# Start-up of the first chunk: its embedding rows handled in two halves, clock-raising matmuls on the tensor engine, and later loading and summing of the FFN weights

A Trainium2 kernel in raw Bass, reviewed for correctness before it was run.

## The reference

~~~python
import numpy as np
import jax
import jax.numpy as jnp
def _softmax(x, axis=-1):
    return jax.nn.softmax(x, axis=axis)
def _gelu(x):
    return jax.nn.gelu(x, approximate=True)
def _silu(x):
    return jax.nn.silu(x)
def _sigmoid(x):
    return jax.nn.sigmoid(x)
def _layernorm(x, axis=-1, eps=1e-05):
    m = jnp.mean(x, axis=axis, keepdims=True)
    v = jnp.var(x, axis=axis, keepdims=True)
    return (x - m) / jnp.sqrt(v + eps)
def _scatter_add(tgt, idx, src, axis=0):
    return tgt.at[idx].add(src)
def _segment_sum(src, seg, n):
    return jax.ops.segment_sum(src, seg, n)
kernel_name = 'mk_lm_tower_d1_tok_ids768_r4_d6cb73'
def setup_inputs(seed: int=0):
    np.random.seed(seed)
    _w = jnp.asarray
    def _rec_inputs():
        import jax
        import jax.numpy as jnp
        _rk = jax.random.key(seed)
        x = jax.random.randint(jax.random.fold_in(_rk, 1), (16, 128), 0, 31921, jnp.int32)
        return x
    x = _rec_inputs()
    def _L0_tok_setup():
        import jax, jax.numpy as jnp
        import numpy as np
        B, L, V, D_MODEL = (1, 512, 8000, 192)
        N_LAYER, D_STATE, EXPAND, D_CONV = (2, 16, 2, 4)
        D_INNER = EXPAND * D_MODEL
        DT_RANK = -(-D_MODEL // D_STATE)
        EPS = 1e-05
        def _rmsnorm(x, w):
            return x * jax.lax.rsqrt(jnp.mean(x * x, axis=-1, keepdims=True) + EPS) * w
        def _selective_scan(u, delta, A, Bm, Cm, D):
            deltaA = jnp.exp(delta[..., None] * A)
            dBu = delta[..., None] * Bm[:, :, None, :] * u[..., None]
            def comb(c1, c2):
                a1, b1 = c1
                a2, b2 = c2
                return (a2 * a1, a2 * b1 + b2)
            _, h = jax.lax.associative_scan(comb, (deltaA, dBu), axis=1)
            y = jnp.einsum('bldn,bln->bld', h, Cm)
            return y + u * D
        def _mamba_block(x, in_proj_w, conv_w, conv_b, x_proj_w, dt_proj_w, dt_proj_b, A_log, D, out_proj_w):
            xz = x @ in_proj_w
            xr, res = jnp.split(xz, 2, axis=-1)
            xc = jax.lax.conv_general_dilated(jnp.swapaxes(xr, 1, 2), conv_w, (1,), [(D_CONV - 1, 0)], feature_group_count=D_INNER, dimension_numbers=('NCH', 'OIH', 'NCH'))
            xr = jax.nn.silu(jnp.swapaxes(xc + conv_b[:, None], 1, 2))
            A = -jnp.exp(A_log)
            x_dbl = xr @ x_proj_w
            dt, Bm, Cm = jnp.split(x_dbl, [DT_RANK, DT_RANK + D_STATE], axis=-1)
            delta = jax.nn.softplus(dt @ dt_proj_w + dt_proj_b)
            y = _selective_scan(xr, delta, A, Bm, Cm, D)
            return y * jax.nn.silu(res) @ out_proj_w
        key = jax.random.key(seed)
        ks = jax.random.split(key, 12)
        s = 0.02
        inp = {'input_ids': jax.random.randint(ks[0], (B, L), 0, V), 'emb': jax.random.normal(ks[1], (V, D_MODEL), jnp.float32) * s, 'norm_w': jnp.ones((N_LAYER, D_MODEL), jnp.float32), 'in_proj_w': jax.random.normal(ks[2], (N_LAYER, D_MODEL, 2 * D_INNER), jnp.float32) * s, 'conv_w': jax.random.normal(ks[3], (N_LAYER, D_INNER, 1, D_CONV), jnp.float32) * s, 'conv_b': jnp.zeros((N_LAYER, D_INNER), jnp.float32), 'x_proj_w': jax.random.normal(ks[4], (N_LAYER, D_INNER, DT_RANK + 2 * D_STATE), jnp.float32) * s, 'dt_proj_w': jax.random.normal(ks[5], (N_LAYER, DT_RANK, D_INNER), jnp.float32) * s, 'dt_proj_b': jax.random.normal(ks[6], (N_LAYER, D_INNER), jnp.float32) * s, 'A_log': jnp.tile(jnp.log(jnp.arange(1, D_STATE + 1, dtype=jnp.float32)), (N_LAYER, D_INNER, 1)), 'D': jnp.ones((N_LAYER, D_INNER), jnp.float32), 'out_proj_w': jax.random.normal(ks[7], (N_LAYER, D_INNER, D_MODEL), jnp.float32) * s}
        return inp
    _L0_tok_all = _L0_tok_setup()
    _L0_tok_in = {k: v for k, v in _L0_tok_all.items() if k in ('emb', 'norm_w', 'in_proj_w', 'conv_w', 'conv_b', 'x_proj_w', 'dt_proj_w', 'dt_proj_b', 'A_log', 'D', 'out_proj_w')}
    del _L0_tok_all
    def _L0_attn_setup():
        import jax, jax.numpy as jnp
        import numpy as np
        import math
        DIM = 192
        NUM_HEADS = 12
        HEAD_DIM = DIM // NUM_HEADS
        ORDER = 2
        SCALE = HEAD_DIM ** (-0.5)
        key = jax.random.key(seed)
        ks = jax.random.split(key, 5)
        B, N, C = (8, 256, DIM)
        x = jax.random.normal(ks[0], (B, N, C), dtype=jnp.float32)
        w_qkv = jax.random.normal(ks[1], (C, 3 * C), dtype=jnp.float32) * C ** (-0.5)
        w_proj = jax.random.normal(ks[2], (C, C), dtype=jnp.float32) * C ** (-0.5)
        b_proj = jax.random.normal(ks[3], (C,), dtype=jnp.float32) * 0.02
        return {'x': x, 'w_qkv': w_qkv, 'w_proj': w_proj, 'b_proj': b_proj}
    _L0_attn_all = _L0_attn_setup()
    _L0_attn_in = {k: v for k, v in _L0_attn_all.items() if k in ('w_qkv', 'w_proj', 'b_proj')}
    del _L0_attn_all
    def _L0_ffn_setup():
        import jax, jax.numpy as jnp
        import numpy as np
        EPS_NORM = 1e-06
        EPS_Q = 1e-05
        def rmsnorm(x, g):
            return x * jax.lax.rsqrt(jnp.mean(x * x, axis=-1, keepdims=True) + EPS_NORM) * g
        def activation_quant(x):
            scale = 127.0 / jnp.maximum(jnp.max(jnp.abs(x), axis=-1, keepdims=True), EPS_Q)
            return jnp.clip(jnp.round(x * scale), -128, 127) / scale
        def weight_quant(w):
            scale = 1.0 / jnp.maximum(jnp.mean(jnp.abs(w)), EPS_Q)
            return jnp.clip(jnp.round(w * scale), -1, 1) / scale
        def bitlinear(x, w, g):
            x_norm = rmsnorm(x, g)
            x_q = x_norm + jax.lax.stop_gradient(activation_quant(x_norm) - x_norm)
            w_q = w + jax.lax.stop_gradient(weight_quant(w) - w)
            return jnp.einsum('bsd,od->bso', x_q, w_q)
        key = jax.random.key(seed)
        k1, k2, k3 = jax.random.split(key, 3)
        B, S, D, H = (8, 1024, 192, 512)
        x = jax.random.normal(k1, (B, S, D), dtype=jnp.float32)
        w_in = jax.random.normal(k2, (2 * H, D), dtype=jnp.float32) * 0.002
        w_out = jax.random.normal(k3, (D, H), dtype=jnp.float32) * 0.002
        g_in = jnp.ones((D,), dtype=jnp.float32)
        g_out = jnp.ones((H,), dtype=jnp.float32)
        return {'x': x, 'w_in': w_in, 'g_in': g_in, 'w_out': w_out, 'g_out': g_out}
    _L0_ffn_all = _L0_ffn_setup()
    _L0_ffn_in = {k: v for k, v in _L0_ffn_all.items() if k in ('w_in', 'g_in', 'w_out', 'g_out')}
    del _L0_ffn_all
    return {'x': x, 'L0_tok_emb': _L0_tok_in['emb'], 'L0_tok_norm_w': _L0_tok_in['norm_w'], 'L0_tok_in_proj_w': _L0_tok_in['in_proj_w'], 'L0_tok_conv_w': _L0_tok_in['conv_w'], 'L0_tok_conv_b': _L0_tok_in['conv_b'], 'L0_tok_x_proj_w': _L0_tok_in['x_proj_w'], 'L0_tok_dt_proj_w': _L0_tok_in['dt_proj_w'], 'L0_tok_dt_proj_b': _L0_tok_in['dt_proj_b'], 'L0_tok_A_log': _L0_tok_in['A_log'], 'L0_tok_D': _L0_tok_in['D'], 'L0_tok_out_proj_w': _L0_tok_in['out_proj_w'], 'L0_attn_w_qkv': _L0_attn_in['w_qkv'], 'L0_attn_w_proj': _L0_attn_in['w_proj'], 'L0_attn_b_proj': _L0_attn_in['b_proj'], 'L0_ffn_w_in': _L0_ffn_in['w_in'], 'L0_ffn_g_in': _L0_ffn_in['g_in'], 'L0_ffn_w_out': _L0_ffn_in['w_out'], 'L0_ffn_g_out': _L0_ffn_in['g_out']}
def reference(x, L0_tok_emb, L0_tok_norm_w, L0_tok_in_proj_w, L0_tok_conv_w, L0_tok_conv_b, L0_tok_x_proj_w, L0_tok_dt_proj_w, L0_tok_dt_proj_b, L0_tok_A_log, L0_tok_D, L0_tok_out_proj_w, L0_attn_w_qkv, L0_attn_w_proj, L0_attn_b_proj, L0_ffn_w_in, L0_ffn_g_in, L0_ffn_w_out, L0_ffn_g_out):
    import jax
    import jax.numpy as jnp
    def _L0_tok_ref(input_ids, emb, norm_w, in_proj_w, conv_w, conv_b, x_proj_w, dt_proj_w, dt_proj_b, A_log, D, out_proj_w):
        import jax, jax.numpy as jnp
        import numpy as np
        B, L, V, D_MODEL = (1, 512, 8000, 192)
        N_LAYER, D_STATE, EXPAND, D_CONV = (2, 16, 2, 4)
        D_INNER = EXPAND * D_MODEL
        DT_RANK = -(-D_MODEL // D_STATE)
        EPS = 1e-05
        def _rmsnorm(x, w):
            return x * jax.lax.rsqrt(jnp.mean(x * x, axis=-1, keepdims=True) + EPS) * w
        def _selective_scan(u, delta, A, Bm, Cm, D):
            deltaA = jnp.exp(delta[..., None] * A)
            dBu = delta[..., None] * Bm[:, :, None, :] * u[..., None]
            def comb(c1, c2):
                a1, b1 = c1
                a2, b2 = c2
                return (a2 * a1, a2 * b1 + b2)
            _, h = jax.lax.associative_scan(comb, (deltaA, dBu), axis=1)
            y = jnp.einsum('bldn,bln->bld', h, Cm)
            return y + u * D
        def _mamba_block(x, in_proj_w, conv_w, conv_b, x_proj_w, dt_proj_w, dt_proj_b, A_log, D, out_proj_w):
            xz = x @ in_proj_w
            xr, res = jnp.split(xz, 2, axis=-1)
            xc = jax.lax.conv_general_dilated(jnp.swapaxes(xr, 1, 2), conv_w, (1,), [(D_CONV - 1, 0)], feature_group_count=D_INNER, dimension_numbers=('NCH', 'OIH', 'NCH'))
            xr = jax.nn.silu(jnp.swapaxes(xc + conv_b[:, None], 1, 2))
            A = -jnp.exp(A_log)
            x_dbl = xr @ x_proj_w
            dt, Bm, Cm = jnp.split(x_dbl, [DT_RANK, DT_RANK + D_STATE], axis=-1)
            delta = jax.nn.softplus(dt @ dt_proj_w + dt_proj_b)
            y = _selective_scan(xr, delta, A, Bm, Cm, D)
            return y * jax.nn.silu(res) @ out_proj_w
        x = emb[input_ids]
        for i in range(N_LAYER):
            x = x + _mamba_block(_rmsnorm(x, norm_w[i]), in_proj_w[i], conv_w[i], conv_b[i], x_proj_w[i], dt_proj_w[i], dt_proj_b[i], A_log[i], D[i], out_proj_w[i])
        return x
    def _L0_attn_ref(x, w_qkv, w_proj, b_proj):
        import jax, jax.numpy as jnp
        import numpy as np
        import math
        DIM = 192
        NUM_HEADS = 12
        HEAD_DIM = DIM // NUM_HEADS
        ORDER = 2
        SCALE = HEAD_DIM ** (-0.5)
        B, N, C = x.shape
        H, Dh = (NUM_HEADS, HEAD_DIM)
        qkv = (x @ w_qkv).reshape(B, N, 3, H, Dh)
        qkv = jnp.transpose(qkv, (2, 0, 3, 1, 4))
        q, k, v = (qkv[0], qkv[1], qkv[2])
        q = q * SCALE
        qk = jnp.einsum('bhnd,bhmd->bhnm', q, k)
        attn = jnp.ones_like(qk)
        x_power = qk
        for i in range(1, ORDER + 1):
            attn = attn + x_power / math.factorial(i)
            if i < ORDER:
                x_power = x_power * qk
        attn = jax.nn.relu(attn)
        attn = attn / jnp.sum(attn, axis=-1, keepdims=True)
        out = jnp.einsum('bhnm,bhmd->bhnd', attn, v)
        out = jnp.transpose(out, (0, 2, 1, 3)).reshape(B, N, C)
        return out @ w_proj + b_proj
    def _L0_ffn_ref(x, w_in, g_in, w_out, g_out):
        import jax, jax.numpy as jnp
        import numpy as np
        EPS_NORM = 1e-06
        EPS_Q = 1e-05
        def rmsnorm(x, g):
            return x * jax.lax.rsqrt(jnp.mean(x * x, axis=-1, keepdims=True) + EPS_NORM) * g
        def activation_quant(x):
            scale = 127.0 / jnp.maximum(jnp.max(jnp.abs(x), axis=-1, keepdims=True), EPS_Q)
            return jnp.clip(jnp.round(x * scale), -128, 127) / scale
        def weight_quant(w):
            scale = 1.0 / jnp.maximum(jnp.mean(jnp.abs(w)), EPS_Q)
            return jnp.clip(jnp.round(w * scale), -1, 1) / scale
        def bitlinear(x, w, g):
            x_norm = rmsnorm(x, g)
            x_q = x_norm + jax.lax.stop_gradient(activation_quant(x_norm) - x_norm)
            w_q = w + jax.lax.stop_gradient(weight_quant(w) - w)
            return jnp.einsum('bsd,od->bso', x_q, w_q)
        h = bitlinear(x, w_in, g_in)
        up, gate = jnp.split(h, 2, axis=-1)
        y = jax.nn.silu(gate) * up
        return bitlinear(y, w_out, g_out)
    h = _L0_tok_ref(x, L0_tok_emb, L0_tok_norm_w, L0_tok_in_proj_w, L0_tok_conv_w, L0_tok_conv_b, L0_tok_x_proj_w, L0_tok_dt_proj_w, L0_tok_dt_proj_b, L0_tok_A_log, L0_tok_D, L0_tok_out_proj_w)
    h = h + _L0_attn_ref(_layernorm(h, axis=-1), L0_attn_w_qkv, L0_attn_w_proj, L0_attn_b_proj)
    h = h + _L0_ffn_ref(_layernorm(h, axis=-1), L0_ffn_w_in, L0_ffn_g_in, L0_ffn_w_out, L0_ffn_g_out)
    return h
_drawn_inputs = setup_inputs
def setup_inputs(seed=0):
    import zlib
    import numpy as np
    out = dict(_drawn_inputs(seed))
    spreads = {'L0_tok_norm_w': (1.0, 0.2),
     'L0_tok_conv_b': (0.0, 0.1),
     'L0_tok_D': (1.0, 0.2),
     'L0_ffn_g_in': (1.0, 0.6),
     'L0_ffn_g_out': (1.0, 0.6)}
    factors = {'L0_tok_conv_w': 3.271,
     'L0_tok_x_proj_w': 8.0,
     'L0_tok_dt_proj_w': 200.0,
     'L0_tok_dt_proj_b': 197.984,
     'L0_tok_A_log': 200.0,
     'L0_ffn_w_in': 6.915,
     'L0_ffn_w_out': 7.224}
    for name, (base, spread) in spreads.items():
        noise = np.random.default_rng([zlib.crc32(name.encode()), seed]).standard_normal(out[name].shape)
        drawn = base * np.exp(spread * noise) if base else spread * noise
        out[name] = jnp.asarray(drawn.astype(out[name].dtype))
    for name, factor in factors.items():
        out[name] = (out[name] * factor).astype(out[name].dtype)
    return out
~~~

## The kernel before

This version passed the check below.

Parts that the change does not touch are left out, as marked.

~~~python
from contextlib import ExitStack
import concourse.bass as bass
from concourse import mybir
ALU = mybir.AluOpType
ACT = mybir.ActivationFunctionType
AX_X = mybir.AxisListType.X
F32 = mybir.dt.float32
BF16 = mybir.dt.bfloat16
I32 = mybir.dt.int32
U32 = mybir.dt.uint32
P = 128
SEQ, LEN = 16, 128
VOCAB, D = 8000, 192
KH, KP = 2, 96
NL = 2
DI, CI = 384, 3
NS = 16
TAPS = 4
R = 12
NG, SG = 4, 4
GT = SG * LEN
B_AT, C_AT, XM = 0, 32, 125
STEP_AT = (32, 64, 96)
DT_IN, STEP_ROWS = 16, 29
HEADS, HD = 12, 16
JH, CH = 4, 3
HS = 32
F = 512
FC = F // P
EPS_RMS, EPS_LN, EPS_FFN, EPS_Q = 1e-5, 1e-5, 1e-6, 1e-5
QMAX = 127.0
RNE = 12582912.0
LOG_MAX = 88.7
UNDERFLOW = -110.0
DECAYING = NS - 1
DVE_U, PE_U, ACT_U = 15, 2, 4
EXP_LN, SILU = "natural_log_exp_and_others", "silu_and_others"
NJ = NL * NG
CHUNKS = range(NJ)
T_BANKS = ((0, 1), (4, 5), (7, 3), (5, 1), (7, 1), (7, 0), (1, 1), (4, 5))
IN_BANKS = ((1, 0, 2, 3, 6, 7), (5, 4, 0, 3, 6, 1), (6, 3, 5, 0, 7, 2), (4, 1, 1, 3, 0, 7), (1, 2, 7, 4, 6, 0), (3,
    2, 6, 4, 0, 5), (2, 1, 4, 7, 1, 0), (5, 2, 3, 7, 5, 3))
XP_BANKS = (2, 1, 7, 7, 4, 5, 5, 6)
S_BANKS = ((7, 0, 5), (7, 2, 4), (0, 5, 6), (6, 3, 5), (5, 0, 7), (2, 0, 7), (4, 2, 6), (3, 1, 4))
B_BANKS = (1, 0, 4, 3, 3, 1, 4, 5)
G_BANKS = (6, 3, 1, 6, 0, 0, 1, 2)
C_BANKS = (3, 2, 0, 1, 6, 3, 0, 0)
COUNT_BANKS = (7, 3, 7, 5, 6, 4, 3, 6)
STATE_BANKS = (5, 5, 7, 2, 2, 4, 5, 5)
O_BANKS = ((4, 3), (2, 4), (5, 2), (3, 4), (5, 7), (2, 0), (1, 2), (7, 0))
WSUM_BANK = 4
TX_BANKS = ((7, 5), (6, 0), (1, 2), (4, 1))
Q_BANKS = ((5, 7), (3, 2), (2, 5), (6, 3))
K_BANKS = ((7, 6), (0, 4), (3, 7), (1, 2))
V_BANKS = ((6, 5), (3, 0), (2, 0), (5, 1))
SC_BANKS = ((1, 7, 3), (6, 0, 2), (4, 3, 7), (4, 7, 6), (2, 1, 6), (4, 3, 7), (1, 2, 6), (1, 3, 4), (5, 0, 3), (1,
    4, 6), (0, 3, 5), (2, 4, 3), (3, 2, 6), (0, 4, 3), (6, 7, 3), (3, 6, 7))
PV_BANKS = (1, 5, 3, 4, 3, 5, 5, 1, 2, 0, 7, 0, 2, 1, 0, 3)
SUM_BANKS = (1, 4, 3, 5, 3, 3, 5, 7, 1, 6, 4, 4, 6, 2, 0, 1)
TA_BANKS = (5, 5, 4, 4, 5, 7, 2, 7, 2, 3, 0, 5, 0, 1, 3, 1)
PJ_BANKS = (7, 1, 0, 1, 0, 2, 7, 0, 2, 3, 4, 2, 0, 0, 0, 3)
TI_BANKS = (6, 1, 7, 1, 3, 5, 0, 5, 5, 2, 6, 1, 1, 1, 6, 5)
TH_BANKS = (0, 1, 7, 2, 7, 5, 0, 3, 5, 3, 0, 3, 2, 2, 6, 7)
DN_BANKS = (6, 1, 1, 2, 5, 7, 0, 5, 2, 5, 0, 3, 5, 2, 6, 7)
UP_BANKS = ((5, 7), (2, 0), (6, 4), (5, 6), (2, 6), (0, 5), (4, 0), (1, 5), (6, 5), (3, 5), (6, 3), (3, 1), (6, 1),
    (2, 1), (0, 6), (6, 2))
def build(nc, ids, emb, norm_w, in_w, conv_w, conv_b, x_w, dt_w, dt_b, a_log, d_skip, out_w,
          w_qkv, w_proj, b_proj, ffn_in_t, g_in, ffn_out_t, g_out, out):
    with ExitStack() as ctx:
        def sb(name, shape, dt=F32):
            return ctx.enter_context(nc.sbuf_tensor(name, shape, dt))
        def sem(name):
            return ctx.enter_context(nc.semaphore(name))
        bank = ctx.enter_context(nc.psum_tensor("bank", [P, 8, GT], F32))
# ... lines 75 to 136 left out
        SLOT = CI * GT
        SQ = CH * JH * (P + 1)
# ... lines 139 to 165 left out
        win_f = arena[0:KP, at:at + KH * 2 * F]
        wout_f = arena[:, at + KH * 2 * F:at + KH * 2 * F + FC * D]
        bst = sb("bst", [P, SEQ, 6])
        mv = sb("mv", [P, SEQ, 2])
        rden = sb("rden", [P, 2, HEADS])
        csum = sb("csum", [P, 2, CH])
        amax1, amax2, step1, step2, deq1, deq2, ssq, ms2, ms3 = (
            sb(n, [P, SEQ]) for n in ("amax1", "amax2", "step1", "step2", "deq1", "deq2", "ssq", "ms2", "ms3"))
        most1, most2, inv1, inv2 = (sb(n, [P, SEQ, 2]) for n in ("most1", "most2", "inv1", "inv2"))
        ld_ids, ld_rate, ld_in, ld_xp, ld_out, ld_late = (
            sem(n) for n in ("ld_ids", "ld_rate", "ld_in", "ld_xp", "ld_out", "ld_late"))
        wx_ready = sem("wx_ready")
        gathered = [sem(f"gathered{g}") for g in range(NG)]
        const_ready, ident_zero, pad_ready, steps_clear, one_rows_ready, prep, rate_step = (
            sem(n) for n in ("const_ready", "ident_zero", "pad_ready", "steps_clear", "one_rows_ready", "prep", "rate_step"))
        idf_ready, idx_ready = sem("idf_ready"), sem("idx_ready")
        ms_ready, ms_raised, rstd_ready, xs_ready = (sem(n) for n in ("ms_ready", "ms_raised", "rstd_ready", "xs_ready"))
        tr_ready, xt_ready = sem("tr_ready"), sem("xt_ready")
        x_ready, z_ready, tap0, u_ready, sz_ready = (sem(n) for n in ("x_ready", "z_ready", "tap0", "u_ready", "sz_ready"))
        conv = [sem(f"conv{c}") for c in range(CI)]
        xp_ready, dbl_ready, bc_ready = sem("xp_ready"), sem("dbl_ready"), sem("bc_ready")
        s_ready, abs_done, relu_done, exp_done, u1_done, err_done, ln_done, rest_done, delta_ready, du_ready = (
            sem(n) for n in ("s_ready", "abs_done", "relu_done", "exp_done", "u1_done", "err_done", "ln_done",
                             "rest_done", "delta_ready", "du_ready"))
        short_ready, count_ready, flag_ready = sem("short_ready"), sem("count_ready"), sem("flag_ready")
# ... lines 191 to 217 left out
        IN_LOADS, XP_LOADS, OUT_LOADS, LATE_LOADS = 16 * 6, 16 * 7, 16, 16 * 8
        PREP = 7
        def seqs(ap):
            return ap.rearrange("p (s t) -> p s t", t=LEN)
        def seat(s):
# ... lines 223 to 226 left out
        def _(sp):
            sp.dma_start(idi[:, :], ids).then_inc(ld_ids, 16)
            sp.dma_start(win[:, 0, :], in_w[0, :, 0:2 * DI]).then_inc(ld_in, 16)
            sp.dma_start(win_rest[:, 0, :], in_w[0, :, 2 * DI:]).then_inc(ld_in, 16)
            sp.dma_start(xw_in[:, :, :, :], x_w).then_inc(ld_xp, 16)
            sp.wait_ge(steps_clear, 1)
            for c, at in enumerate(STEP_AT):
                cols = slice(c * P, (c + 1) * P)
                sp.dma_start(wdt[at + DT_IN:at + DT_IN + R, :, cols], dt_w.rearrange("l r n -> r l n")[:, :, cols])\
                    .then_inc(ld_xp, 16)
                sp.dma_start(wdt[at + DT_IN + R:at + STEP_ROWS, :, cols], dt_b.rearrange("(a l) n -> a l n", a=1)[:, :, cols])\
                    .then_inc(ld_xp, 16)
            sp.dma_start(wout[:, 0, :, :], out_w[0].rearrange("(c p) n -> p c n", p=P)).then_inc(ld_out, 16)
            sp.wait_ge(gathered[0], 16 * SG)
            sp.dma_start(win_f.rearrange("p (k n) -> p k n", k=KH), ffn_in_t.rearrange("(k p) n -> p k n", p=KP))\
                .then_inc(ld_f, 16)
            sp.dma_start(wout_f.rearrange("p (c n) -> p c n", c=FC), ffn_out_t.rearrange("(c p) n -> p c n", p=P))\
                .then_inc(ld_f, 16)
            sp.dma_start(win[:, 1, :], in_w[1, :, 0:2 * DI]).then_inc(ld_late, 16)
            sp.dma_start(win_rest[:, 1, :], in_w[1, :, 2 * DI:]).then_inc(ld_late, 16)
            sp.dma_start(wout[:, 1, :, :], out_w[1].rearrange("(c p) n -> p c n", p=P)).then_inc(ld_late, 16)
            sp.dma_start(wa[:, :], w_qkv[:, 0:4 * D]).then_inc(ld_late, 16)
            sp.dma_start(wb[:, :], w_qkv[:, 4 * D:]).then_inc(ld_late, 16)
            sp.dma_start(wp[0:KP, :, :], w_proj.rearrange("(k p) n -> p k n", p=KP)).then_inc(ld_late, 16)
            sp.dma_start(gout[:, :], g_out.rearrange("(a n) -> a n", a=1).broadcast_to([P, F])).then_inc(ld_gain, 16)
            for s in range(SEQ):
                sp.wait_ge(h_out, s + 1)
                sp.dma_start(out[s], h[:, s, :]).then_inc(stored, 16)
            sp.wait_ge(stored, 16 * SEQ)
        @block.scalar
        def _(act):
# ... lines 258 to 305 left out
            def exponential(j, c):
                act.wait_ge(abs_done, 3 * j + c + 1)
                nc.scalar.activation(dl[:, j % NG, c, :], dl[:, j % NG, c, :], ACT.Exp,
                                     scale=-1.0).then_inc(exp_done, 1)
            def one_plus(j, c):
                act.wait_ge(exp_done, 3 * j + c + 1)
# ... lines 312 to 320 left out
            def silu_gate_in(j, c):
                act.wait_ge(z_ready, 3 * j + (1, 3, 3)[c])
                if j >= NG:
                    act.wait_ge(gated, 3 * (j - NG) + c + 1)
                nc.scalar.activation(sz[:, j % NG, c, :], bank[:, IN_BANKS[j][CI + c], :], ACT.Silu).then_inc(sz_ready, 1)
            def take_xt(j, k):
                act.wait_ge(tr_ready, 2 * j + k + 1)
                if j >= 2:
                    for c in range(CI):
                        act.wait_ge(x_ready, 3 * (j - 2) + c + 1)
                        act.wait_ge(z_ready, 3 * (j - 2) + c + 1)
                nc.scalar.activation(xtr[:, j % 2, k, :], bank[:, T_BANKS[j][k], :], ACT.Identity,
                                     scale=nw[:, j // NG, k:k + 1]).then_inc(xt_ready, 1)
            def decays(j, c):
                act.wait_ge(delta_ready, 3 * j + c + 1)
                if j:
                    act.wait_ge(scan_done, 3 * (j - 1) + c + 1)
                act.wait_ge(scan_dve, j * DECAYING * DVE_U)
                nc.scalar.activation(seqs(da[:, c, :])[:, :, 1:], seqs(dl[:, j % NG, c, :])[:, :, 1:], ACT.Exp,
                                     scale=decay[:, j // NG, c, 0:1]).then_inc(da_ready, 1)
            def square_sums(j):
                g = j % NG
                act.wait_ge(gathered[g], 16 * SG)
                if j >= NG:
                    act.wait_ge(h_added, 2 * (j - NG) + 2)
                if j >= 2:
                    act.wait_ge(tr_ready, 2 * (j - 2) + 2)
                for i in range(SG):
                    t = g * SG + i
                    nc.scalar.activation(xsr[:, j % 2, i, :], h[:, t, :], ACT.Square,
                                         scale=D ** -0.5, accum_out=ms[:, t:t + 1]).then_inc(ms_ready, 1)
            def scale(j):
                act.wait_ge(rstd_ready, j + 1)
                for i in range(SG):
                    t = j % NG * SG + i
                    last = nc.scalar.activation(xsr[:, j % 2, i, :], h[:, t, :], ACT.Identity, scale=rstd[:, t:t + 1])
                last.then_inc(xs_ready, 1)
            def states_act(j):
                act.wait_ge(flag_ready, j + 1)
                memoryless = act.value_load(flag[0:1, j % 2:j % 2 + 1], min_val=0, max_val=1)
                with act.If(memoryless == 1):
                    act.sem_inc(scan_act, ACT_U * DECAYING)
                with act.Else():
                    for c in range(CI):
                        act.wait_ge(scan_done, 3 * j + c + 1)
                    with act.Fori(1, NS) as n:
# ... lines 367 to 369 left out
                        nc.scalar.activation(picked[:, :], ones[0:C_AT + NS, :], ACT.Identity,
                                             scale=pick[:, bass.ds(n, 1)]).then_inc(scan_act, 1)
                        for c in range(CI):
                            nc.scalar.activation(seqs(da[:, c, :])[:, :, 1:], seqs(dl[:, j % NG, c, :])[:, :, 1:],
                                                 ACT.Exp, scale=decay[:, j // NG, c, bass.ds(n, 1)]).then_inc(scan_act, 1)
            def take_x(g, k):
                if g == 0:
# ... lines 377 to 387 left out
            def take_q(g, t):
# ... lines 389 to 398 left out
                for o in range(2):
                    nc.scalar.activation(q2[g % 2][:, t, o, :], bank[0:KP, Q_BANKS[g][t], :], ACT.Identity,
                                         scale=parity[:, o:o + 1]).then_inc(q_out, 1)
            def take_k(g, t):
                if g == 0:
# ... lines 404 to 412 left out
            def square_scores(s):
# ... lines 414 to 417 left out
                for r in range(CH):
# ... lines 419 to 421 left out
                    nc.scalar.activation(sq[s % 2][:, r, :, 0:P], bank[:, SC_BANKS[s][r], :].rearrange("p (j n) -> p j n", j=JH),
                                         ACT.Square, scale=HD ** -0.5, bias=1.0).then_inc(sq_ready, 1)
            def take_v(g, b):
                if g == 0:
# ... lines 426 to 464 left out
            def silu_gate(s):
# ... lines 466 to 471 left out
                nc.scalar.activation(sg[:, s % 2, :], bank[:, UP_BANKS[s][1], :], ACT.Silu,
                                     scale=deq1[:, s:s + 1]).then_inc(sg_ready, 1)
            def square_hidden(s):
                if s == 0:
                    act.wait_ge(o_ready, 12)
                act.wait_ge(y_done, s + 1)
                act.wait_ge(ssq_ready, s)
                nc.scalar.activation(sqj, y[:, s % 2, :], ACT.Square, accum_out=ssq[:, s:s + 1]).then_inc(ssq_ready, 1)
            def take_hidden(s):
                if s == 0:
                    act.wait_ge(delta_ready, CI * NJ)
                act.wait_ge(y_turned, s + 1)
                if s >= 2:
                    act.wait_ge(dn_ready, s - 1)
                nc.scalar.activation(yt[:, s % 2, :, :], bank[:, TH_BANKS[s], :].rearrange("p (c n) -> p c n", c=FC),
                                     ACT.Identity, bias=neg_rne[:, :]).then_inc(yt_ready, 1)
            square_sums(0)
            scale(0)
            take_xt(0, 0)
            take_xt(0, 1)
            square_sums(1)
            scale(1)
            first_tap(0, 0)
            first_tap(0, 1)
            take_xt(1, 0)
            take_xt(1, 1)
            square_sums(2)
            silus()
            silu_gate_in(0, 0)
            first_tap(0, 2)
# ... lines 502 to 912 left out
            take_hidden(12)
            take_hidden(13)
            take_hidden(14)
            take_hidden(15)
        @block.tensor
        def _(pe):
            pe.wait_ge(const_ready, 7)
            pe.wait_ge(prep, PREP)
            def weight_sums():
                pe.wait_ge(wsum_ready, 2)
                nc.tensor.matmul(bank[:, WSUM_BANK, 0:2], ones[:, :], wsum[:, :], start=True, stop=True)\
                    .then_inc(wtot_ready, 1)
            def keep_clock(n, b):
                for _ in range(n):
                    nc.tensor.matmul(bank[:, b, 0:P], ident[:, :], ident[:, :], start=True, stop=True)
            def turn_in(j, k):
                pe.wait_ge(xs_ready, j + 1)
                for i in range(SG):
                    last = nc.tensor.transpose(bank[:, T_BANKS[j][k], i * LEN:(i + 1) * LEN],
                                               xsr[:, j % 2, i, k * (D - P):k * (D - P) + P], ident[:, :])
                last.then_inc(tr_ready, 1)
            def project_in(j, q):
                pe.wait_ge(xt_ready, 2 * j + 2)
                pe.wait_ge(ld_in, IN_LOADS)
                if j >= NG:
                    pe.wait_ge(ld_late, LATE_LOADS)
                for i in range(2):
                    m = 2 * q + i
                    nc.tensor.matmul(bank[:, IN_BANKS[j][m], :], win[:, j // NG, m * P:(m + 1) * P], xtr[:, j % 2, i, :],
                                     start=True, stop=False)
            def project_rest(j, q):
                pe.wait_ge(xt_ready, 2 * j + 2)
                rest = win_rest[:, j // NG, q * P:(q + 1) * P]
                nc.tensor.matmul(bank[:, IN_BANKS[j][2 * q], :], rest[64:P, :], xtr[64:P, j % 2, 1, :], start=False,
                                 stop=True).then_inc(x_ready if 2 * q < CI else z_ready, 1)
                nc.tensor.matmul(bank[:, IN_BANKS[j][2 * q + 1], :], rest[0:64, :], xtr[0:64, j % 2, 0, :], start=False,
                                 stop=True).then_inc(x_ready if 2 * q + 1 < CI else z_ready, 1)
            def project_x(j):
                pe.wait_ge(u_ready, 3 * j + 3)
# ... lines 952 to 956 left out
            def project_steps(j):
                pe.wait_ge(dbl_ready, j + 1)
                for c, at in enumerate(STEP_AT):
                    nc.tensor.matmul(bank[:, S_BANKS[j][c], :], wdt[at:at + STEP_ROWS, j // NG, c * P:(c + 1) * P],
                                     dbl[at:at + STEP_ROWS, j % 2, :], start=True, stop=True).then_inc(s_ready, 1)
            def spread_b(j):
                pe.wait_ge(dbl_ready, j + 1)
                nc.tensor.matmul(bank[:, B_BANKS[j], :], picked0[B_AT:B_AT + NS, :], dbl[B_AT:B_AT + NS, j % 2, :],
                                 start=True, stop=True).then_inc(b_ready, 1)
            def spread_cg(j):
                pe.wait_ge(dbl_ready, j + 1)
                pe.wait_ge(bc_ready, j + 1)
                nc.tensor.matmul(bank[:, C_BANKS[j], :], picked0[C_AT:C_AT + NS, :], dbl[C_AT:C_AT + NS, j % 2, :],
                                 start=True, stop=True).then_inc(c_ready, 1)
                nc.tensor.matmul(bank[:, G_BANKS[j], :], not_first[:, :], bc[:, j % 2, :],
                                 start=True, stop=True).then_inc(g_ready, 1)
            def states_pe(j):
                pe.wait_ge(flag_ready, j + 1)
# ... lines 975 to 1094 left out
            def turn_input(s):
# ... lines 1096 to 1099 left out
                last.then_inc(qx_turned, 1)
            def project_up(s, half):
                pe.wait_ge(qxt_ready, s + 1)
                for k in range(KH):
# ... lines 1104 to 1106 left out
            def turn_hidden(s):
                pe.wait_ge(y_rounded, s + 1)
                for c in range(FC):
                    last = nc.tensor.transpose(bank[:, TH_BANKS[s], c * P:(c + 1) * P], yg[:, s % SG, c * P:(c + 1) * P],
                                               ident[:, :])
                last.then_inc(y_turned, 1)
            def project_down(s):
                pe.wait_ge(yt_ready, s + 1)
                for c in range(FC):
                    last = nc.tensor.matmul(bank[:, DN_BANKS[s], 0:D], yt[:, s % 2, c, :], wq2[:, c, :],
                                            start=(c == 0), stop=(c == FC - 1))
                last.then_inc(dn_ready, 1)
            turn_in(0, 0)
            turn_in(0, 1)
            pe.wait_ge(xt_ready, 2)
            project_in(0, 0)
            project_in(0, 1)
            project_rest(0, 0)
            project_rest(0, 1)
            turn_in(1, 0)
            turn_in(1, 1)
            project_in(0, 2)
            pe.wait_ge(xt_ready, 4)
            project_in(1, 0)
            project_rest(0, 2)
            project_rest(1, 0)
# ... lines 1133 to 1737 left out
        def _(pool):
            nc.gpsimd.memset(ident[:, :], 0.0).then_inc(ident_zero, 1)
            nc.gpsimd.memset(ones[:, :], 1.0).then_inc(const_ready, 1)
            nc.gpsimd.memset(neg_half[:, :], -0.5).then_inc(const_ready, 1)
            pool.wait_ge(ident_zero, 1)
            nc.gpsimd.affine_select(out=ident[:, :], in_=ident[:, :], compare_op=ALU.not_equal, fill=1.0, base=0,
                                    pattern=[[-1, P]], channel_multiplier=1).then_inc(const_ready, 1)
            pool.wait_ge(const_ready, 3)
            nc.gpsimd.tensor_copy(ident_b[:, :], ident[:, :]).then_inc(const_ready, 1)
            pool.wait_ge(const_ready, 4)
            nc.gpsimd.tensor_copy(pick[0:C_AT, :], ident[0:C_AT, 0:NS]).then_inc(const_ready, 1)
            pool.wait_ge(const_ready, 5)
            nc.gpsimd.tensor_copy(pick[C_AT:C_AT + NS, :], ident[C_AT:C_AT + NS, C_AT:C_AT + NS]).then_inc(const_ready, 1)
            pool.wait_ge(const_ready, 6)
            nc.gpsimd.tensor_copy(picked0[:, :], pick[:, 0:1].broadcast_to([C_AT + NS, P])).then_inc(const_ready, 1)
            pool.wait_ge(const_ready, 7)
            pool.wait_ge(idx_ready, 1)
            def gather(g):
                for s in range(g * SG, (g + 1) * SG):
                    nc.gpsimd.indirect_dma_start(
                        out=h[:, s, :], out_offset=None, in_=emb,
                        in_offset=bass.IndirectOffsetOnAxis(ap=idx[:, s:s + 1], axis=0)).then_inc(gathered[g], 16)
            def root_inverse_in(j):
                pool.wait_ge(ms_raised, j + 1)
                t = slice(j % NG * SG, (j % NG + 1) * SG)
                nc.gpsimd.tensor_tensor(rstd[:, t], ms[:, t], neg_half[:, t], ALU.pow).then_inc(rstd_ready, 1)
            def rest(j, c):
                pool.wait_ge(err_done, 3 * j + c + 1)
                pool.wait_ge(relu_done, 3 * j + c + 1)
                nc.gpsimd.tensor_tensor(relu_s[:, c, :], relu_s[:, c, :], dl[:, j % NG, c, :],
                                        ALU.subtract).then_inc(rest_done, 1)
            def step_times_input(j, c):
                pool.wait_ge(delta_ready, 3 * j + c + 1)
                g = j % NG
                nc.gpsimd.tensor_tensor(du[:, g, c, :], dl[:, g, c, :], xc[:, g, c, :], ALU.mult).then_inc(du_ready, 1)
            def gate(j, c):
                pool.wait_ge(scan_dve, (j + 1) * DECAYING * DVE_U)
# ... lines 1775 to 1778 left out
            def add_first(j, c):
                pool.wait_ge(p_done, 3 * j + c + 1)
                pool.wait_ge(ud_done, 3 * j + c + 1)
                nc.gpsimd.tensor_tensor(yv[:, c, :], yv[:, c, :], bx[:, c, :], ALU.add).then_inc(yv_done, 1)
            def root_inverse(g):
                s = slice(g * SG, (g + 1) * SG)
                pool.wait_ge(var1, g + 1)
                nc.gpsimd.tensor_tensor(rstd[:, s], ms[:, s], neg_half[:, s], ALU.pow).then_inc(rstd1, 1)
            def input_root(s):
                pool.wait_ge(var2, s + 1)
                nc.gpsimd.tensor_tensor(most1[:, s, 0:1], ms2[:, s:s + 1], half[:, 0:1], ALU.pow)\
                    .then_inc(root1_ready, 1)
            def gain(s):
# ... lines 1792 to 1795 left out
                if s >= SG:
                    pool.wait_ge(y_turned, s - SG + 1)
                nc.gpsimd.tensor_tensor(yg[:, s % SG, :], y[:, s % 2, :], gout[:, :], ALU.mult).then_inc(yg_ready, 1)
            def hidden_root(s):
                pool.wait_ge(var3, s + 1)
                nc.gpsimd.tensor_tensor(most2[:, s, 0:1], ms3[:, s:s + 1], half[:, 0:1], ALU.pow)\
                    .then_inc(root2_ready, 1)
            def ones_scores():
# ... lines 1804 to 1806 left out
                for b in range(2):
                    nc.gpsimd.memset(sq[b][:, :, :, P:P + 1], 1.0).then_inc(ones_sq, 1)
            def ones_columns(b):
                chunks = (5, NJ)[b]
                pool.wait_ge(scan_dve, chunks * DECAYING * DVE_U)
                if b == 0:
                    pool.wait_ge(du_ready, CI * chunks)
                    pool.wait_ge(da_ready, CI * chunks)
                else:
                    pool.wait_ge(t_ready, CI * chunks)
                    pool.wait_ge(bx_ready, CI * chunks)
                nc.gpsimd.memset(va[b][:, :, :, HD:HS], 0.0).then_inc(ones_col, 1)
                pool.wait_ge(ones_col, 2 * b + 1)
                nc.gpsimd.memset(va[b][:, :, :, HD:HD + 1], 1.0).then_inc(ones_col, 1)
            gather(0)
            gather(1)
            root_inverse_in(0)
            gather(2)
            root_inverse_in(1)
            gather(3)
            root_inverse_in(2)
            rest(0, 0)
            root_inverse_in(3)
            step_times_input(0, 0)
            rest(0, 1)
            rest(0, 2)
            step_times_input(0, 1)
            step_times_input(0, 2)
            rest(1, 0)
# ... lines 1836 to 1984 left out
        def _(dve):
            nc.vector.memset(wx[:, :, :, :], 0.0).then_inc(pad_ready, 1)
            nc.vector.memset(wdt[:, :, :], 0.0).then_inc(steps_clear, 1)
            nc.vector.memset(half[:, :], 0.5).then_inc(pad_ready, 1)
            nc.vector.memset(neg_rne[:, :], -RNE).then_inc(pad_ready, 1)
            nc.vector.memset(wsum[:, :], 0.0).then_inc(wstep, 1)
# ... lines 1991 to 1995 left out
            dve.wait_ge(idf_ready, 2)
            nc.vector.tensor_tensor(idn[:, :], idf[:, :], idn[:, :], ALU.add).then_inc(idf_ready, 1)
            dve.wait_ge(idf_ready, 3)
            nc.vector.tensor_scalar(idx[:, :], idn[:, :], 0.0, float(VOCAB - 1), ALU.max, ALU.min).then_inc(idx_ready, 1)
            dve.wait_ge(const_ready, 3)
            nc.vector.tensor_reduce(parity[:, :], ident[0:KP, 0:KP].rearrange("p (a o w) -> p o a w", o=2, w=HD),
                                    mybir.AxisListType.XY, ALU.add).then_inc(seeded, 1)
            nc.vector.tensor_reduce(one_rows[:, :], ident[:, STEP_AT[0] + DT_IN + R:P:STEP_AT[0]], AX_X, ALU.add)\
                .then_inc(one_rows_ready, 1)
            dve.wait_ge(ld_rate, 16)
            nc.vector.tensor_scalar(decay[:, :, :, :], decay[:, :, :, :], LOG_MAX, None, ALU.min).then_inc(rate_step, 1)
            nc.vector.memset(seqs(arena[:, CI * GT:2 * CI * GT])[:, :, 0:1], 0.0).then_inc(prep, 1)
            dve.wait_ge(rate_step, 2)
            nc.vector.tensor_scalar(decay[:, :, :, :], decay[:, :, :, :], -1.0, None, ALU.mult).then_inc(prep, 1)
            dve.wait_ge(prep, 1)
            nc.vector.memset(not_first[0:1, :], 0.0).then_inc(prep, 1)
            dve.wait_ge(prep, 4)
            nc.vector.tensor_reduce(weakest[:, :, :], decay[:, :, :, 1:], AX_X, ALU.max).then_inc(prep, 1)
            dve.wait_ge(prep, 5)
            nc.vector.tensor_scalar(weakest[:, :, :], weakest[:, :, :], 1.0 / UNDERFLOW, None, ALU.mult).then_inc(prep, 1)
            dve.wait_ge(prep, 6)
            nc.vector.reciprocal(enough[:, :, :], weakest[:, :, :]).then_inc(prep, 1)
            def weight_magnitudes():
                dve.wait_ge(wstep, 1)
                dve.wait_ge(ld_f, 16 * 2)
                nc.vector.tensor_reduce(wsum[0:KP, 0:1], win_f, AX_X, ALU.add, apply_absolute_value=True).then_inc(wsum_ready, 1)
                nc.vector.tensor_reduce(wsum[:, 1:2], wout_f, AX_X, ALU.add, apply_absolute_value=True).then_inc(wsum_ready, 1)
            def ternary_weights():
                dve.wait_ge(wtot_ready, 1)
# ... lines 2025 to 2029 left out
                dve.wait_ge(wstep, 4)
                for j, w in ((0, win_f), (1, wout_f)):
                    n = KP if j == 0 else P
                    nc.vector.tensor_scalar(w, w, winv[0:n, j:j + 1], RNE, ALU.mult, ALU.add).then_inc(wstep, 1)
                dve.wait_ge(wstep, 6)
                for w in (win_f, wout_f):
                    nc.vector.tensor_scalar(w, w, RNE, 1.0, ALU.subtract, ALU.min).then_inc(wstep, 1)
                dve.wait_ge(wstep, 8)
                nc.vector.tensor_scalar(wq1[:, :, :].rearrange("p k n -> p (k n)"), win_f, -1.0, None, ALU.max).then_inc(wstep, 1)
                nc.vector.tensor_scalar(wq2[:, :, :].rearrange("p c n -> p (c n)"), wout_f, -1.0, None, ALU.max).then_inc(wstep, 1)
                nc.vector.tensor_scalar(wmean[:, :], wmean[:, :], 1.0 / QMAX, None, ALU.mult).then_inc(wstep, 1)
                dve.wait_ge(wstep, 11)
            def raise_squares(j):
                dve.wait_ge(ms_ready, 4 * j + 4)
                t = slice(j % NG * SG, (j % NG + 1) * SG)
                nc.vector.tensor_scalar(ms[:, t], ms[:, t], EPS_RMS, None, ALU.add).then_inc(ms_raised, 1)
            def b_times_c(j):
                dve.wait_ge(dbl_ready, j + 1)
                if j >= 2:
                    dve.wait_ge(g_ready, j - 1)
                nc.vector.tensor_tensor(bc[:, j % 2, :], dbl[B_AT:B_AT + NS, j % 2, :],
                                        bank[C_AT:C_AT + NS, XP_BANKS[j], :], ALU.mult).then_inc(bc_ready, 1)
            def error(j, c):
                g = j % NG
                dve.wait_ge(u1_done, 3 * j + c + 1)
                nc.vector.scalar_tensor_tensor(dl[:, g, c, :], bank[:, S_BANKS[j][c], :], 1.0, dl[:, g, c, :],
                                               ALU.subtract, ALU.subtract).then_inc(err_done, 1)
            def convolve(j, c, tap):
# ... lines 2058 to 2061 left out
                nc.vector.scalar_tensor_tensor(
                    acc, seqs(bank[:, IN_BANKS[j][c], :])[:, :, 0:LEN - tap],
                    cw[:, j // NG, c, TAPS - 1 - tap:TAPS - tap], acc, ALU.mult, ALU.add).then_inc(conv[c], 1)
            def delta(j, c):
                dve.wait_ge(rest_done, 3 * j + c + 1)
# ... lines 2067 to 2069 left out
                nc.vector.tensor_tensor_reduce(dl[:, j % NG, c, :], bank[:, S_BANKS[j][c], :], relu_s[:, c, :], 1.0, 3.0e38,
                                               ALU.add, ALU.min, dmin[:, j % 2, c:c + 1]).then_inc(delta_ready, 1)
            def largest_shortfall(j):
                dve.wait_ge(delta_ready, 3 * j + 3)
# ... lines 2074 to 2084 left out
            def scan_first(j, c):
                dve.wait_ge(da_ready, 3 * j + c + 1)
                dve.wait_ge(bx_ready, 3 * j + c + 1)
                nc.vector.tensor_tensor_scan(bx[:, c, :], da[:, c, :], bx[:, c, :], 0.0, ALU.mult,
                                             ALU.add).then_inc(scan_done, 1)
            def memoryless_states(j, c):
                dve.wait_ge(g_ready, j + 1)
# ... lines 2092 to 2096 left out
            def skip(j, c):
                dve.wait_ge(t_ready, 3 * j + c + 1)
                nc.vector.scalar_tensor_tensor(yv[:, c, :], xc[:, j % NG, c, :], dskip[:, j // NG, c:c + 1], yv[:, c, :],
                                               ALU.mult, ALU.add).then_inc(ud_done, 1)
            def times_c(j, c):
                dve.wait_ge(c_ready, j + 1)
# ... lines 2103 to 2213 left out
            def largest_input(s):
                dve.wait_ge(xg_ready, s + 1)
                nc.vector.tensor_reduce(amax1[:, s:s + 1], xg[:, s % SG, :], AX_X, ALU.max,
                                        apply_absolute_value=True).then_inc(amax1_ready, 1)
            def input_variance(s):
                dve.wait_ge(stat2, 2 * s + 2)
                nc.vector.tensor_scalar(ms2[:, s:s + 1], mv[:, s, 1:2], 1.0 + EPS_FFN, EPS_FFN * EPS_LN, ALU.mult,
                                        ALU.add).then_inc(var2, 1)
            def input_most(s):
                dve.wait_ge(root1_ready, s + 1)
# ... lines 2224 to 2229 left out
            def input_step(s):
                dve.wait_ge(inv1_ready, s + 1)
                nc.vector.tensor_scalar(step1[:, s:s + 1], inv1[:, s, 1:2], QMAX, None, ALU.mult).then_inc(step1_ready, 1)
                nc.vector.tensor_scalar(deq1[:, s:s + 1], most1[:, s, 1:2], inv1[:, s, 0:1], wmean[:, 0:1], ALU.mult,
                                        ALU.mult).then_inc(deq1_ready, 1)
            def round_input(s):
                dve.wait_ge(step1_ready, s + 1)
                nc.vector.tensor_scalar(xg[:, s % SG, :], xg[:, s % SG, :], step1[:, s:s + 1], RNE, ALU.mult,
                                        ALU.add).then_inc(x_rounded, 1)
            def hidden(s):
                if s == 0:
# ... lines 2241 to 2248 left out
            def largest_hidden(s):
                dve.wait_ge(yg_ready, s + 1)
                nc.vector.tensor_reduce(amax2[:, s:s + 1], yg[:, s % SG, :], AX_X, ALU.max,
                                        apply_absolute_value=True).then_inc(amax2_ready, 1)
            def hidden_variance(s):
                dve.wait_ge(ssq_ready, s + 1)
# ... lines 2255 to 2264 left out
            def hidden_step(s):
                dve.wait_ge(inv2_ready, s + 1)
                nc.vector.tensor_scalar(step2[:, s:s + 1], inv2[:, s, 1:2], QMAX, None, ALU.mult).then_inc(step2_ready, 1)
                nc.vector.tensor_scalar(deq2[:, s:s + 1], most2[:, s, 1:2], inv2[:, s, 0:1], wmean[:, 1:2], ALU.mult,
                                        ALU.mult).then_inc(deq2_ready, 1)
            def round_hidden(s):
                dve.wait_ge(step2_ready, s + 1)
                nc.vector.tensor_scalar(yg[:, s % SG, :], yg[:, s % SG, :], step2[:, s:s + 1], RNE, ALU.mult,
                                        ALU.add).then_inc(y_rounded, 1)
            def add_ffn(s):
                dve.wait_ge(dn_ready, s + 1)
                dve.wait_ge(deq2_ready, s + 1)
                nc.vector.scalar_tensor_tensor(h[:, s, :], bank[:, DN_BANKS[s], 0:D], deq2[:, s:s + 1], h[:, s, :],
                                               ALU.mult, ALU.add).then_inc(h_out, 1)
            dve.wait_ge(prep, PREP)
            raise_squares(0)
            raise_squares(1)
            weight_magnitudes()
            convolve(0, 0, 1)
            convolve(0, 1, 1)
            convolve(0, 0, 2)
            convolve(0, 0, 3)
            raise_squares(2)
            convolve(0, 1, 2)
            convolve(0, 1, 3)
            convolve(0, 2, 1)
            convolve(0, 2, 2)
            convolve(1, 0, 1)
            convolve(0, 2, 3)
            convolve(1, 0, 2)
            convolve(1, 1, 1)
            convolve(1, 0, 3)
            convolve(1, 2, 1)
            convolve(1, 1, 2)
            convolve(1, 1, 3)
# ... lines 2300 to 2902 left out
def kernel(**inputs):
# ... lines 2904 to 2935 left out
    aps = [nc.dram_tensor(name, a.shape, mybir.dt.from_np(a.dtype), kind="ExternalInput").ap()
           for name, a in arrays.items()]
    out = nc.dram_tensor("out", (SEQ, LEN, D), F32, kind="ExternalOutput").ap()
# ... lines 2939 to 2942 left out
~~~

## The change

The first chunk's gather, RMS statistics, scaling and transposes are split into two pairs of sequences, so that work on sequences 0 and 1 starts before sequences 2 and 3 have landed. Throwaway matmuls run before, between and after the first transposes, so that the tensor engine's clock is up when the first projection begins. The large FFN weight loads now wait for the second chunk's gather too, and their magnitude reduction on the vector engine moves behind the first convolution taps, so neither delays the start.

~~~diff
--- before.py
+++ after.py
@@ -174,8 +174,9 @@
         most1, most2, inv1, inv2 = (sb(n, [P, SEQ, 2]) for n in ("most1", "most2", "inv1", "inv2"))
         ld_ids, ld_rate, ld_in, ld_xp, ld_out, ld_late = (
             sem(n) for n in ("ld_ids", "ld_rate", "ld_in", "ld_xp", "ld_out", "ld_late"))
         wx_ready = sem("wx_ready")
+        first_rows = sem("first_rows")
         gathered = [sem(f"gathered{g}") for g in range(NG)]
         const_ready, ident_zero, pad_ready, steps_clear, one_rows_ready, prep, rate_step = (
             sem(n) for n in ("const_ready", "ident_zero", "pad_ready", "steps_clear", "one_rows_ready", "prep", "rate_step"))
         idf_ready, idx_ready = sem("idf_ready"), sem("idx_ready")
@@ -236,9 +237,11 @@
                     .then_inc(ld_xp, 16)
                 sp.dma_start(wdt[at + DT_IN + R:at + STEP_ROWS, :, cols], dt_b.rearrange("(a l) n -> a l n", a=1)[:, :, cols])\
                     .then_inc(ld_xp, 16)
             sp.dma_start(wout[:, 0, :, :], out_w[0].rearrange("(c p) n -> p c n", p=P)).then_inc(ld_out, 16)
-            sp.wait_ge(gathered[0], 16 * SG)
+            sp.wait_ge(first_rows, 32)
+            sp.wait_ge(gathered[0], 32)
+            sp.wait_ge(gathered[1], 16 * SG)
             sp.dma_start(win_f.rearrange("p (k n) -> p k n", k=KH), ffn_in_t.rearrange("(k p) n -> p k n", p=KP))\
                 .then_inc(ld_f, 16)
             sp.dma_start(wout_f.rearrange("p (c n) -> p c n", c=FC), ffn_out_t.rearrange("(c p) n -> p c n", p=P))\
                 .then_inc(ld_f, 16)
@@ -339,19 +342,29 @@
                 nc.scalar.activation(seqs(da[:, c, :])[:, :, 1:], seqs(dl[:, j % NG, c, :])[:, :, 1:], ACT.Exp,
                                      scale=decay[:, j // NG, c, 0:1]).then_inc(da_ready, 1)
             def square_sums(j):
                 g = j % NG
-                act.wait_ge(gathered[g], 16 * SG)
+                act.wait_ge(gathered[g], 16 * SG if g else 32)
                 if j >= NG:
                     act.wait_ge(h_added, 2 * (j - NG) + 2)
                 if j >= 2:
                     act.wait_ge(tr_ready, 2 * (j - 2) + 2)
                 for i in range(SG):
                     t = g * SG + i
                     nc.scalar.activation(xsr[:, j % 2, i, :], h[:, t, :], ACT.Square,
                                          scale=D ** -0.5, accum_out=ms[:, t:t + 1]).then_inc(ms_ready, 1)
+            def square_first(half):
+                act.wait_ge(gathered[0] if half else first_rows, 32)
+                for i in (2 * half, 2 * half + 1):
+                    nc.scalar.activation(xsr[:, 0, i, :], h[:, i, :], ACT.Square,
+                                         scale=D ** -0.5, accum_out=ms[:, i:i + 1]).then_inc(ms_ready, 1)
+            def scale_first(half):
+                act.wait_ge(rstd_ready, half + 1)
+                for i in (2 * half, 2 * half + 1):
+                    last = nc.scalar.activation(xsr[:, 0, i, :], h[:, i, :], ACT.Identity, scale=rstd[:, i:i + 1])
+                last.then_inc(xs_ready, 1)
             def scale(j):
-                act.wait_ge(rstd_ready, j + 1)
+                act.wait_ge(rstd_ready, j + 2)
                 for i in range(SG):
                     t = j % NG * SG + i
                     last = nc.scalar.activation(xsr[:, j % 2, i, :], h[:, t, :], ACT.Identity, scale=rstd[:, t:t + 1])
                 last.then_inc(xs_ready, 1)
@@ -484,10 +497,12 @@
                 if s >= 2:
                     act.wait_ge(dn_ready, s - 1)
                 nc.scalar.activation(yt[:, s % 2, :, :], bank[:, TH_BANKS[s], :].rearrange("p (c n) -> p c n", c=FC),
                                      ACT.Identity, bias=neg_rne[:, :]).then_inc(yt_ready, 1)
-            square_sums(0)
-            scale(0)
+            square_first(0)
+            square_first(1)
+            scale_first(0)
+            scale_first(1)
             take_xt(0, 0)
             take_xt(0, 1)
             square_sums(1)
             scale(1)
@@ -921,13 +936,20 @@
             def weight_sums():
                 pe.wait_ge(wsum_ready, 2)
                 nc.tensor.matmul(bank[:, WSUM_BANK, 0:2], ones[:, :], wsum[:, :], start=True, stop=True)\
                     .then_inc(wtot_ready, 1)
-            def keep_clock(n, b):
+            def raise_clock(n):
                 for _ in range(n):
-                    nc.tensor.matmul(bank[:, b, 0:P], ident[:, :], ident[:, :], start=True, stop=True)
+                    nc.tensor.matmul(bank[:, IN_BANKS[0][5], 0:P], ident[:, :], ones[:, :], start=True, stop=True)
+            def turn_first(half, k):
+                pe.wait_ge(xs_ready, half + 1)
+                for i in (2 * half, 2 * half + 1):
+                    last = nc.tensor.transpose(bank[:, T_BANKS[0][k], i * LEN:(i + 1) * LEN],
+                                               xsr[:, 0, i, k * (D - P):k * (D - P) + P], ident[:, :])
+                if half:
+                    last.then_inc(tr_ready, 1)
             def turn_in(j, k):
-                pe.wait_ge(xs_ready, j + 1)
+                pe.wait_ge(xs_ready, j + 2)
                 for i in range(SG):
                     last = nc.tensor.transpose(bank[:, T_BANKS[j][k], i * LEN:(i + 1) * LEN],
                                                xsr[:, j % 2, i, k * (D - P):k * (D - P) + P], ident[:, :])
                 last.then_inc(tr_ready, 1)
@@ -1115,10 +1137,15 @@
                 for c in range(FC):
                     last = nc.tensor.matmul(bank[:, DN_BANKS[s], 0:D], yt[:, s % 2, c, :], wq2[:, c, :],
                                             start=(c == 0), stop=(c == FC - 1))
                 last.then_inc(dn_ready, 1)
-            turn_in(0, 0)
-            turn_in(0, 1)
+            raise_clock(68)
+            turn_first(0, 0)
+            turn_first(0, 1)
+            raise_clock(12)
+            turn_first(1, 0)
+            turn_first(1, 1)
+            raise_clock(8)
             pe.wait_ge(xt_ready, 2)
             project_in(0, 0)
             project_in(0, 1)
             project_rest(0, 0)
@@ -1751,15 +1778,19 @@
             pool.wait_ge(const_ready, 6)
             nc.gpsimd.tensor_copy(picked0[:, :], pick[:, 0:1].broadcast_to([C_AT + NS, P])).then_inc(const_ready, 1)
             pool.wait_ge(const_ready, 7)
             pool.wait_ge(idx_ready, 1)
-            def gather(g):
-                for s in range(g * SG, (g + 1) * SG):
+            def gather(g, rows=range(SG)):
+                for s in (g * SG + i for i in rows):
                     nc.gpsimd.indirect_dma_start(
                         out=h[:, s, :], out_offset=None, in_=emb,
-                        in_offset=bass.IndirectOffsetOnAxis(ap=idx[:, s:s + 1], axis=0)).then_inc(gathered[g], 16)
+                        in_offset=bass.IndirectOffsetOnAxis(ap=idx[:, s:s + 1], axis=0)).then_inc(gathered[g] if s >= 2 else first_rows, 16)
+            def root_inverse_first(half):
+                pool.wait_ge(ms_raised, half + 1)
+                t = slice(2 * half, 2 * half + 2)
+                nc.gpsimd.tensor_tensor(rstd[:, t], ms[:, t], neg_half[:, t], ALU.pow).then_inc(rstd_ready, 1)
             def root_inverse_in(j):
-                pool.wait_ge(ms_raised, j + 1)
+                pool.wait_ge(ms_raised, j + 2)
                 t = slice(j % NG * SG, (j % NG + 1) * SG)
                 nc.gpsimd.tensor_tensor(rstd[:, t], ms[:, t], neg_half[:, t], ALU.pow).then_inc(rstd_ready, 1)
             def rest(j, c):
                 pool.wait_ge(err_done, 3 * j + c + 1)
@@ -1818,10 +1849,13 @@
                 nc.gpsimd.memset(va[b][:, :, :, HD:HS], 0.0).then_inc(ones_col, 1)
                 pool.wait_ge(ones_col, 2 * b + 1)
                 nc.gpsimd.memset(va[b][:, :, :, HD:HD + 1], 1.0).then_inc(ones_col, 1)
             gather(0)
-            gather(1)
-            root_inverse_in(0)
+            gather(1, (0, 1))
+            root_inverse_first(0)
+            gather(1, (2,))
+            root_inverse_first(1)
+            gather(1, (3,))
             gather(2)
             root_inverse_in(1)
             gather(3)
             root_inverse_in(2)
@@ -2038,8 +2072,12 @@
                 nc.vector.tensor_scalar(wq1[:, :, :].rearrange("p k n -> p (k n)"), win_f, -1.0, None, ALU.max).then_inc(wstep, 1)
                 nc.vector.tensor_scalar(wq2[:, :, :].rearrange("p c n -> p (c n)"), wout_f, -1.0, None, ALU.max).then_inc(wstep, 1)
                 nc.vector.tensor_scalar(wmean[:, :], wmean[:, :], 1.0 / QMAX, None, ALU.mult).then_inc(wstep, 1)
                 dve.wait_ge(wstep, 11)
+            def raise_first(half):
+                dve.wait_ge(ms_ready, 2 * half + 2)
+                t = slice(2 * half, 2 * half + 2)
+                nc.vector.tensor_scalar(ms[:, t], ms[:, t], EPS_RMS, None, ALU.add).then_inc(ms_raised, 1)
             def raise_squares(j):
                 dve.wait_ge(ms_ready, 4 * j + 4)
                 t = slice(j % NG * SG, (j % NG + 1) * SG)
                 nc.vector.tensor_scalar(ms[:, t], ms[:, t], EPS_RMS, None, ALU.add).then_inc(ms_raised, 1)
@@ -2276,15 +2314,16 @@
                 dve.wait_ge(deq2_ready, s + 1)
                 nc.vector.scalar_tensor_tensor(h[:, s, :], bank[:, DN_BANKS[s], 0:D], deq2[:, s:s + 1], h[:, s, :],
                                                ALU.mult, ALU.add).then_inc(h_out, 1)
             dve.wait_ge(prep, PREP)
-            raise_squares(0)
+            raise_first(0)
+            raise_first(1)
             raise_squares(1)
-            weight_magnitudes()
             convolve(0, 0, 1)
             convolve(0, 1, 1)
             convolve(0, 0, 2)
             convolve(0, 0, 3)
+            weight_magnitudes()
             raise_squares(2)
             convolve(0, 1, 2)
             convolve(0, 1, 3)
             convolve(0, 2, 1)
~~~

## The check

The check is the build for the chip, then a run in the instruction-level simulator with its race detector on. The run must end, and the outputs must be finite and agree with the reference within bounds. The ways it can end:

A. it passes
B. a data race: two accesses to the same memory (SBUF, PSUM or DRAM) that nothing orders, a PSUM bank conflict among them
C. a semaphore race: a wait that different increments can meet, or an increment or clear that is not ordered with a wait and can change what the wait sees
D. deadlock or hang: instructions wait on each other for ever, whether the build finds the cycle, the simulator stops, or the run times out
E. NaN or inf turns up in an output or on the way
F. wrong values: finite, but they differ from the reference by more than the check allows
G. a read of memory that was never written or still holds another tile's data, or an access out of bounds
H. the build refuses the kernel: no space, an operand or instruction that the hardware rules do not allow, or a check of the builder such as low-precision accumulation
I. the chip stops the program with an error

## The review, before the run

**Gather semaphores.** `gather(0)` sends sequences 0 and 1 to `first_rows` (2×16 = 32) and 2 and 3 to `gathered[0]` (32). Every visible wait on `gathered[0]` was lowered: SP's, `square_first(1)`'s, and `square_sums` with `16 * SG if g else 32`, which also covers chunk 4. `gathered[1]` still reaches 64 over three calls of `gather(1, ...)`. Each wait asks for the full total, so no partial sum of DMAs in flight can meet one. A remaining wait for 64 on `gathered[0]` in the omitted code would hang; none is visible.

**Counts shifted by one.**
- `ms_ready`: `square_first` gives 2+2, so `4 * j + 4` still holds in `raise_squares`. `raise_first` waits for 2 and 4.
- `ms_raised`: two from `raise_first`, then one per chunk, so chunk j is number j+2. `root_inverse_in` waits for `j + 2`.
- `rstd_ready`: the same shift, and `scale` waits for `j + 2`.
- `xs_ready`: the same shift, and `turn_in` waits for `j + 2`.
- `tr_ready`: only half 1 increments, so chunk 0 still gives 2, as `take_xt` and `square_sums(2)` expect.

Each of these has one incrementing engine, in program order. ACT running ahead to `ms_ready` 3 or 4 cannot make the wait for 2 mean anything else.

**Deadlock.** Pool holds `gather(1, (2,))` behind `root_inverse_first(0)`. That needs `raise_first(0)`, then `square_first(0)`, then `first_rows`, already issued. `gather(1, (3,))` needs half 1, hence `gathered[0]`, also already issued. SP's new wait on `gathered[1]` needs only this chain; the visible SP loads for `ld_in`, `ld_xp` and `ld_out` precede it. ACT reaches `square_sums(1)` after `take_xt(0, 1)`, which needs only PE and `scale_first`. No cycle.

**Buffers.** `raise_first(0)` changes `ms[:, 0:2]` while ACT may write columns 2 and 3: disjoint. The halves of `rstd` and `xsr` are disjoint too. The overwrite of the Square scratch in `xsr` by `scale_first` is ordered through `ms_ready`, `ms_raised` and `rstd_ready`. Reuse of `xsr[:, 0]` by chunk 2 waits for `tr_ready` 2, after all eight transposes in PE order.

**PSUM.** `raise_clock` writes bank `IN_BANKS[0][5]` = 7. The first transposes use banks 0 and 1, and chunk 1's use 4 and 5. ACT reads banks 0 and 1 while the last eight dummy matmuls write bank 7, so they do not collide. Bank 7's first real owner is `project_in(0, 2)`, on the same engine with `start=True`. The transposes of half 0 carry no increment, but the later increment follows them in PE order. The PSUM page of the Trainium skill says that clearing the written bits leaves the data, so half 1's transposes leave half 0's columns alone.

**Operands.** `ones` supplies 128 output partitions in `weight_sums`, so it has 128 columns, matching `0:P`. Its use with `wsum` there points to fp32, like `ident`. `const_ready` 7 covers both.

**Moved reduction.** PE waits explicitly on `wsum_ready`, and `ternary_weights` on `wtot_ready`. The first four convolutions no longer imply that it has finished. However, `win_f` must survive until `ternary_weights` anyway, so arena users cannot have relied on that. The preceding convolutions need PE work placed before any `weight_sums` call. The weight loads wait for more than before, so their ordering after earlier work is only stronger.

**Numerics.** The arithmetic per row is unchanged.

**Least trusted.** `keep_clock` is removed. No visible line calls it, and the diff edits no call, so a call left in the omitted PE sequence would fail with a name error at build. Replacing the helper instead of adding beside it suggests it was unused. One more semaphore is within the limit judging by the visible list.

A 0.87, B 0.03, C 0.01, D 0.03, E 0.005, F 0.01, G 0.005, H 0.035, I 0.005

Forecast: A.

## The result

The version passed the check. It also gave the right result on a Trainium2 chip.

## Why

The change splits one chunk's start into two halves. The risk lies in the counts, because three semaphores now receive one increment more than the number of chunks.

**Gathers.** Sequences 0 and 1 signal `first_rows` and sequences 2 and 3 signal `gathered[0]`, through `.then_inc(gathered[g] if s >= 2 else first_rows, 16)`. Each gets 2 × 16 = 32, and every visible wait on either asks for 32. `gathered[1]` gets 2 + 1 + 1 gathers of 16, which is 64, as its waits ask.

The separate semaphore matters. Had all four gathers stayed on `gathered[0]` with a wait for 32 for the first half, increments from later gathers could have met that wait. The DMA page of the Trainium skill says that a partial value does not tell which bytes have landed. A visible wait left at 64 on `gathered[0]` would never have been met. Neither slip was run.

**Shifted counts.** `ms_raised`, `rstd_ready` and `xs_ready` each get two increments for chunk 0, then one per chunk, so chunk j is number j + 2. The waits in `root_inverse_in`, `scale` and `turn_in` all say `j + 2`. With `turn_in` left at `j + 1`, `turn_in(1, 0)` would have been released by `scale_first(1)`, before `scale(1)` had written `xsr[:, 1]`. `ms_ready` still gets four per chunk, and `tr_ready` still gets two for chunk 0 because of `if half:`.

**Order across engines.** Pool issues all of `gather(0)` first. `root_inverse_first(0)` waits for `raise_first(0)`, which waits for `square_first(0)`, which waits for `first_rows`. The second half follows the same path with `gathered[0]`. The gathers for sequences 6 and 7 stand behind those two steps, but neither step needs them. The new wait of SP for `gathered[1]` therefore ends.

**The moved reduction.** In the vector engine's order, `weight_magnitudes()` now stands behind four `convolve` calls of chunk 0, channels 0 and 1. Their input in PSUM is completed by `project_rest(0, 0)`, which stands in the printed part of the tensor engine's list with no `weight_sums` call before it. A `weight_sums` call ahead of that line would have closed a cycle: the tensor engine waiting for `wsum_ready`, and the vector engine held before its reduction by convolutions without input.

**PSUM.** `raise_clock` writes bank `IN_BANKS[0][5]`, which is 7. Chunk 0's transposes use banks 0 and 1. `IN_BANKS[0][0]` is 1 and `IN_BANKS[0][1]` is 0, so index 0 or 1 in the helper would have been wrong: `raise_clock(12)` would have overwritten the first 128 columns of a bank already holding half 0's transposes, and `raise_clock(8)` would have written it while the scalar engine might be reading it. That was not run. With index 5, the first real writer is `project_in(0, 2)` on the same engine, with `start=True`. Banks 0 and 1 are written again by `project_in(0, 0)` only after `pe.wait_ge(xt_ready, 2)`.

**Helper removal.** `keep_clock` is gone, and the version built and ran, so no executed line calls it.

The run settles that the lines left out agree with the new counts, but shows none of them. No run leaves out a single part of the change, and nothing shown tells whether the start became faster.

## On a chip

A simulator pass leaves open whether real timing upsets the order and whether 68, 12 and 8 throwaway matmuls raise the clock; the right result on the Trainium2 chip answers the first for that run and says nothing of the second. The TensorE page of the Trainium skill puts the warm-up at about 3.4 µs of activity in a free-running window, so the gain may vary from run to run; no timing is shown.

## The review in hindsight

The forecast was right. The deciding step was the recount: "so chunk j is number j+2", checked against each of the shifted waits, together with "Each wait asks for the full total, so no partial sum of DMAs in flight can meet one."

Two places were thin. "The preceding convolutions need PE work placed before any `weight_sums` call" is the sentence that excludes a cycle, yet it names no line. `project_rest(0, 0)` in the printed tensor engine list, with no `weight_sums` before it, would have closed it. The PSUM paragraph follows bank 7 but does not mention that `project_in(0, 0)` and `project_in(0, 1)` write banks 1, 0, 2 and 3, two of which hold chunk 0's transposes; `pe.wait_ge(xt_ready, 2)` orders that.

The doubt about a leftover `keep_clock` call was fair, since the lines that could hold one are left out.

## What to carry to other kernels

When one step of a loop is split in two, recount each semaphore it feeds and check that each later wait moved by as much as that semaphore's own count did, including a later trip that uses the same semaphore again. Give each half of a group of DMAs its own semaphore and wait for its full total, since a partial value does not tell which transfer has landed. When work moves later in one engine's list, check that what now stands before it does not need an engine already waiting for that work. For throwaway matmuls, look up the bank number and find who holds that bank at each place where they run.
